# A change to a kernel

A Trainium2 kernel in raw Bass. Each change is traced through the code before it is run; then its result is given, and at the end why.

## The inputs

From the reference program:

~~~python
kernel_name = 'mk_xattn_ffn_d2_seqx_r8_4af31b'
~~~

The reference program's inputs, by name, type and shape:

~~~text
x: float32 [32, 128, 128]
ctx_1024: float32 [32, 120, 128]
L0_xattn_in_proj_weight: float32 [384, 128]
L0_xattn_in_proj_bias: float32 [384]
L0_xattn_out_proj_weight: float32 [128, 128]
L0_xattn_out_proj_bias: float32 [128]
L0_xattn_lambda_q1: float32 [4]
L0_xattn_lambda_k1: float32 [4]
L0_xattn_lambda_q2: float32 [4]
L0_xattn_lambda_k2: float32 [4]
L0_ffn_w_qkv: float32 [128, 384]
L0_ffn_w_o: float32 [128, 128]
L0_ffn_g1: float32 [128]
L0_ffn_b1: float32 [128]
L0_ffn_wg: float32 [128, 8]
L0_ffn_w1: float32 [8, 128, 512]
L0_ffn_bb1: float32 [8, 512]
L0_ffn_w2: float32 [8, 512, 128]
L0_ffn_bb2: float32 [8, 128]
L0_ffn_g2: float32 [128]
L0_ffn_b2: float32 [128]
L1_xattn_Wq: float32 [128, 128]
L1_xattn_bq: float32 [128]
L1_xattn_Wk: float32 [128, 128]
L1_xattn_bk: float32 [128]
L1_xattn_Wv: float32 [128, 128]
L1_xattn_bv: float32 [128]
L1_xattn_Wo: float32 [128, 128]
L1_xattn_bo: float32 [128]
L1_ffn_router_w: float32 [4, 128, 4]
L1_ffn_router_b: float32 [4, 4]
L1_ffn_ln_g: float32 [4, 4, 128]
L1_ffn_ln_b: float32 [4, 4, 128]
L1_ffn_w1: float32 [4, 4, 128, 512]
L1_ffn_b1: float32 [4, 4, 512]
L1_ffn_w2: float32 [4, 4, 512, 128]
L1_ffn_b2: float32 [4, 4, 128]
~~~

## The kernel

This version passes the check below. Parts that the changes do not touch are left out, as marked.

~~~python
from contextlib import ExitStack
import concourse.bass as bass
from concourse import mybir
F32 = mybir.dt.float32
BF16 = mybir.dt.bfloat16
F32R = mybir.dt.float32r
I32 = mybir.dt.int32
ALU = mybir.AluOpType
ACT = mybir.ActivationFunctionType
AX = mybir.AxisListType
P = 128
HEADS = 16
HD = P // HEADS
QUAD = 32
BANK = 512
EPS = 1e-5
LAMBDA_INIT = 0.2
CB = 4
CT = CB * P
NEG = -1.0e30
def after(eng, sem, value):
    if not isinstance(value, int) or value > 0:
        eng.wait_ge(sem, value)
# ... lines 24 to 27 left out
        self.eng, self.sem, self.base, self.n = eng, sem, 0, 0
    def slot(self, base):
        self.base, self.n = base, 0
    def link(self, ins):
        self.n += 1
        ins.then_inc(self.sem, 1)
        self.eng.wait_ge(self.sem, self.base + self.n)
# ... lines 35 to 46 left out
def attention(nc, env, tag, NB, S, NS, causal, diff, norm, d):
# ... lines 48 to 52 left out
    X, H, ident, identb = env.X, env.H, env.ident, env.identb
    VW = QUAD
    QW, KW = nb * P, nb * S
    with ExitStack() as ctx:
        def sb(name, shape, dt=F32):
            return ctx.enter_context(nc.sbuf_tensor(f"{tag}_{name}", shape, dt))
        def ps(name, shape):
            return ctx.enter_context(nc.psum_tensor(f"{tag}_{name}", shape, F32))
        sems = []
        def sem(name):
            sems.append(ctx.enter_context(nc.semaphore(f"{tag}_{name}")))
            return sems[-1]
# ... lines 65 to 68 left out
        NW = nb * (3 if merge else 2 if norm else 1)
        stats = sb("stats", [P, NW, 6])
        mv = sb("mv", [P, 2, NW, 2])
        veps = sb("veps", [P, NW])
        rstd = sb("rstd", [P, 2, NW])
# ... lines 74 to 81 left out
        E = sb("E", [P, 4, 4 * P])
# ... lines 83 to 103 left out
        if route:
            R8 = route["rank"].shape[1]
            hT = sb("hT", [P, QW])
            rw = sb("rw", [P, R8])
# ... lines 108 to 113 left out
            lg = sb("lg", by_expert)
# ... lines 115 to 197 left out
        if route:
# ... lines 199 to 203 left out
            lg_ready = sem("lg_ready")
# ... lines 205 to 240 left out
        def _(sp):
# ... lines 242 to 283 left out
            if route:
                sp.dma_start(rw[:, :], route["rw"]).then_inc(r_in, 16)
# ... lines 286 to 292 left out
            if prep:
                n_parts = 2 * prep["w1"].shape[0]
                sp.dma_start(prep["to"][:, :, 4 * BANK:], prep["bias"]).then_inc(bias_out, 16)
# ... lines 296 to 313 left out
        def _(pool):
# ... lines 315 to 323 left out
            def scatter(n):
                pool.wait_ge(pos_ready, group(n, False) + 1)
                for k in range(nb):
                    for c in range(2):
                        b = nb * n + k
                        nc.gpsimd.indirect_dma_start(route["to"], bass.IndirectOffsetOnAxis(ap=env.pos[:, b, c:c + 1], axis=0),
                                                     H[:, b, :], None).then_inc(env.scattered, 16)
# ... lines 331 to 353 left out
            def add_bias(n):
                pool.wait_ge(xn_ready, n + 1)
                nc.gpsimd.tensor_tensor(X[:, nb * n:nb * n + nb, :], X[:, nb * n:nb * n + nb, :],
                                        bo[:, :].unsqueeze(1).to_broadcast([P, nb, P]), ALU.add).then_inc(bo_added, 1)
# ... lines 358 to 361 left out
            def keys(n, k):
# ... lines 363 to 366 left out
                nc.gpsimd.tensor_tensor(Kbd[:, n % 2, k, :, :], QK[:, n % 3, o:o + S].unsqueeze(1).to_broadcast([P, 4, S]),
                                        mask[:, j:j + 4].unsqueeze(2).to_broadcast([P, 4, S]),
                                        ALU.mult).then_inc(kbd_ready, 1)
            def queries(n, k):
# ... lines 371 to 374 left out
                nc.gpsimd.tensor_tensor(Qbd[:, n % 2, k, :, :], QK[:, n % 3, o:o + P].unsqueeze(1).to_broadcast([P, 4, P]),
                                        mask[:, j:j + 4].unsqueeze(2).to_broadcast([P, 4, P]),
                                        ALU.mult).then_inc(qbd_ready, 1)
# ... lines 378 to 421 left out
        def _(act):
            def source(n):
# ... lines 424 to 426 left out
                nc.scalar.activation(srcT[:, n % 2, :], psS[:, 0:w], ACT.Copy).then_inc(srcT_ready, 1)
            def projections(n):
                act.wait_ge(qk_projected, n + 1)
                after(act, b_full, 8 * (n - 2))
                if causal:
                    nc.scalar.activation(QK[:, n % 3, :], psS[:, 0:QW + KW], ACT.Copy).then_inc(qk_ready, 1)
                    return
                nc.scalar.activation(QK[:, n % 3, QW:QW + KW], psS[:, QW:QW + KW], ACT.Identity, bias=qkb[:, 1:2])
                nc.scalar.activation(QK[:, n % 3, 0:QW], psS[:, 0:QW], ACT.Identity,
                                     bias=qkb[:, 0:1]).then_inc(qk_ready, 1)
            def value_rows(n):
                act.wait_ge(v_projected, n + 1)
                after(act, pv_done, 4 * (n - 2))
                nc.scalar.activation(Va[0:S, n % 3, :, 0:HD], psS[0:S, 0:QW].rearrange("s (h e) -> s h e", e=HD),
                                     ACT.Copy).then_inc(v_ready, 1)
            def maxima(n, k):
# ... lines 443 to 445 left out
                nc.scalar.activation(nMT[:, k, :], bank[:, 0:P], ACT.Copy).then_inc(nmT_ready, 1)
# ... lines 447 to 451 left out
            def values_out(n, k):
                act.wait_ge(pv_done, 4 * n + 2 * k + 2)
                after(act, back_done, 2 * (n - 1) + k + 1)
                nc.scalar.activation(OTs[:, k, :], psO[:, k, :], ACT.Copy).then_inc(ot_ready, 1)
# ... lines 456 to 479 left out
            def route_turned(n):
                act.wait_ge(h_transposed, n + 1)
                after(act, logits_full, n)
                nc.scalar.activation(hT[:, :], psT[:, 0:QW], ACT.Copy).then_inc(hT_ready, 1)
# ... lines 484 to 524 left out
        def _(dve):
# ... lines 526 to 536 left out
            def head_stats(n):
                p = n - 4
                if diff and n in (0, 4):
                    dve.wait_ge(x_rest if n else x_first, 16)
                if merge:
                    dve.wait_ge(x_merged, n + 1)
                statistics(p, HEADN, [X[:, nb * n + k, :] for k in range(nb)], not (merge and has(p + 6)))
            def shifts(p):
                r = p - FIRST
                dve.wait_ge(rstd_ready, r + 1)
                nc.vector.scalar_tensor_tensor(shift[:, r % 2, :], mv[:, r % 2, :, 0], -1.0, rstd[:, r % 2, :],
                                               ALU.mult, ALU.mult).then_inc(shift_ready, 1)
# ... lines 549 to 564 left out
            def tail_att(n, k):
# ... lines 566 to 572 left out
                if not diff:
                    nc.vector.tensor_tensor(att[:, k, :].rearrange("t (n e) -> t n e", e=HD), O[:, :, 0:HD], by,
                                            ALU.mult).then_inc(att_ready, 1)
                    return
                nc.vector.tensor_tensor(pv[:, k, :, :], O[:, :, 0:HD], by, ALU.mult).then_inc(att_step, 1)
# ... lines 578 to 580 left out
                nc.vector.scalar_tensor_tensor(to, two[:, :, 1, :].rearrange("t q (j m) -> t q j m", j=2), nlam[:, 0:1],
                                               two[:, :, 0, :].rearrange("t q (j m) -> t q j m", j=2),
                                               ALU.mult, ALU.add).then_inc(att_ready, 1)
# ... lines 584 to 610 left out
            def route_read(n):
# ... lines 612 to 616 left out
                nc.vector.tensor_copy(lg[:, u:u + nb, :], psT[:, o:o + nb * R8].rearrange("t (j e) -> t j e", e=R8)
                                      ).then_inc(lg_ready, 1)
            def route_pick(q):
# ... lines 620 to 622 left out
                dve.wait_ge(lg_ready, GROUPS[q][-1] + 1)
# ... lines 624 to 636 left out
            def route_count(q):
# ... lines 638 to 642 left out
                link(tt(rk[:, m, :], psT[:, COUNTS:COUNTS + w * R8].rearrange("t (j e) -> t j e", e=R8),
                        env.base[:, :].unsqueeze(1).to_broadcast(many), ALU.add))
                link(tt(env.base[:, :], env.base[:, :], psT[:, TOTALS:TOTALS + R8], ALU.add))
                nc.vector.memset(env.scratch[:, :], 0.0).then_inc(prefix_read, 1)
            def route_place(q):
                link, tt = chain.link, nc.vector.tensor_tensor
                w = nb * len(GROUPS[q])
                m, first = slice(0, w), nb * GROUPS[q][0]
                mine_all = slice(first, first + w)
                for c, mine in ((0, k1), (1, k2)):
                    link(tt(t1[:, m, :], mine[:, m, :], rk[:, m, :], ALU.mult))
# ... lines 654 to 658 left out
                tt(env.wab[:, 1, mine_all], env.wab[:, 0, mine_all], ew[:, m], ALU.mult).then_inc(pos_ready, 1)
            def merge_sum(n):
# ... lines 661 to 663 left out
                for k in range(nb):
                    b = nb * n + k
                    mm = nc.vector.scalar_tensor_tensor(zm[:, n % 2, k, :], ya[:, n % 2, k, 0, :], env.wab[:, 0, b:b + 1], H[:, b, :],
                                                        ALU.mult, ALU.add)
                link(mm)
                for k in range(nb):
                    b = nb * n + k
                    mm = nc.vector.scalar_tensor_tensor(zm[:, n % 2, k, :], ya[:, n % 2, k, 1, :], env.wab[:, 1, b:b + 1],
                                                        zm[:, n % 2, k, :], ALU.mult, ALU.add)
# ... lines 673 to 677 left out
            chain.link(nc.vector.memset(mv[:, :, :, :], 1.0))
            dve.wait_ge(w_in, 16 * n_w)
            chain.link(nc.vector.tensor_scalar(wT[:, 0, :], wT[:, 0, :], SCALE, None, ALU.mult))
            if not causal:
                chain.link(nc.vector.tensor_scalar(qkb[:, 0:1], qkb[:, 0:1], SCALE, None, ALU.mult))
            chain.link(nc.vector.memset(Va[:, :, :, :], 0.0))
            if diff:
                for n in range(2):
                    chain.link(nc.vector.tensor_tensor(lp[:, n, :], lq[:, 2 * n, :], lq[:, 2 * n + 1, :], ALU.mult))
# ... lines 687 to 690 left out
                chain.link(nc.vector.tensor_scalar(bv[:, :], bv[:, :], 1.0 - LAMBDA_INIT, None, ALU.mult))
                chain.link(nc.vector.scalar_tensor_tensor(bv[:, :], bv[:, :], nlam[:, 0:1], bv[:, :],
                                                          ALU.mult, ALU.add))
            nc.vector.memset(Va[:, :, :, HD:HD + 1], 1.0).then_inc(setup_done, 1)
            for p in range(FIRST, LAST):
# ... lines 696 to 708 left out
                if has(p + 4):
                    head_stats(p + 4)
# ... lines 711 to 731 left out
        def _(pe):
            def source(n):
# ... lines 734 to 736 left out
                for k in range(nb):
                    mm = nc.tensor.transpose(psS[:, P * k:P * k + P],
                                             H[:, nb * n + k, :] if causal else xn[:, n % 2, k, :], ident[:, :])
                if not causal:
                    pe.wait_ge(ctx_in[n % 3], 16 * (n // 3 + 1))
                    for k in range(nb):
                        mm = nc.tensor.transpose(psS[:, QW + S * k:QW + S * k + S], cx[0:S, n % 3, k, :],
                                                 ident[0:S, 0:S])
# ... lines 745 to 837 left out
            def back(n, k):
                pe.wait_ge(ot_ready, 2 * n + k + 1)
                for q in range(4):
                    mm = nc.tensor.transpose(psO[:, k, P * q:P * q + P], OTs[:, k, P * q:P * q + P], ident[:, :])
                mm.then_inc(back_done, 1)
            def turn_att(n):
# ... lines 844 to 849 left out
                for k in range(nb):
                    mm = nc.tensor.transpose(psT[:, P * k:P * k + P], att[:, k, :], ident[:, :])
                mm.then_inc(att_transposed, 1)
            def route_turn(n):
# ... lines 854 to 857 left out
                after(pe, lg_ready, min(n, N))
# ... lines 859 to 871 left out
                if has(n):
                    for k in range(nb):
                        mm = nc.tensor.transpose(psT[:, P * k:P * k + P], H[:, nb * n + k, :], ident[:, :])
                    mm.then_inc(h_transposed, 1)
            def route_logits(n):
# ... lines 877 to 880 left out
                for k in range(nb):
                    mm = nc.tensor.matmul(psT[:, o + R8 * k:o + R8 * k + R8], hT[:, P * k:P * k + P], rw[:, :],
                                          start=True, stop=True)
                mm.then_inc(logits_full, 1)
            def project_out(n):
                pe.wait_ge(attT_ready, n + 1)
                if route:
                    after(pe, lg_ready, n - 2)
# ... lines 889 to 932 left out
def mixture(nc, env, tag, E, L, d):
    X, H, ident = env.X, env.H, env.ident
    post = L == 1
    NCH = env.NB // CB
    K = L * NCH
    G = K * E
    FT = 4
    HI, LO = 0, 1
    W1, W2 = 0, 1
    GELU = ACT.Gelu_apprx_tanh if post else ACT.Gelu
    AT = (dict(xT=1, logits=2, pick=3, tanh=4, weigh=5) if post else
          dict(xT=1, logits=1, pick=2, tanh=3, weigh=3))
    with ExitStack() as ctx:
        def sb(name, shape, dt=F32):
            return ctx.enter_context(nc.sbuf_tensor(f"{tag}_{name}", shape, dt))
        def ps(name, shape):
            return ctx.enter_context(nc.psum_tensor(f"{tag}_{name}", shape, F32))
        sems = []
        def sem(name):
            sems.append(ctx.enter_context(nc.semaphore(f"{tag}_{name}")))
            return sems[-1]
        gd = nc.dram_tensor(f"{tag}_gd", (2, E, CT), F32).ap()
        WB = 1 if post else 2
        raw = sb("raw", [P, 2, 2, FT * P])
        ws = sb("ws", [P, WB, E, 2, 2, FT * P], F32R)
        b1 = sb("b1", [P, L * E * FT])
        b2 = sb("b2", [P, L * E])
        rw = sb("rw", [P, L * E])
        rank = sb("rank", [P, E])
        xT = sb("xT", [P, CT])
        xe = sb("xe", [P, 2, 2, CT], F32R)
        lg = sb("lg", [P, CB, E])
# ... lines 965 to 968 left out
        wk = sb("wk", [P, 2, CB, E])
        m1 = sb("m1", [P, CB])
        m2 = sb("m2", [P, CB])
        r1 = sb("r1", [P, CB])
        gap = sb("gap", [P, CB])
        th = sb("th", [P, CB])
# ... lines 975 to 981 stand in the diff
        yT = sb("yT", [P, 2, CT])
        st = sb("st", [P, CB, 6])
        mv = sb("mv", [P, CB, 2])
        veps = sb("veps", [P, CB])
        rstd = sb("rstd", [P, CB])
        z = sb("z", [P, CB, P])
        if post:
            gb = sb("gb", [P, 2, P])
        else:
# ... lines 991 to 996 stand in the diff
        psY = ps("psY", [P, 2, BANK])
        psH = ps("psH", [P, BANK])
        psZ = ps("psZ", [P, BANK])
        c_in = sem("c_in")
        raw_in = [sem("raw_in0"), sem("raw_in1")]
        w_high = sem("w_high")
        w_ready = sem("w_ready")
        b1_full = sem("b1_full")
        b1_ready = sem("b1_ready")
# ... lines 1006 to 1013 stand in the diff
        tanh_ready = sem("tanh_ready")
        comb_ready = sem("comb_ready")
        gd_written = sem("gd_written")
        gs_in = [sem("gs_in0"), sem("gs_in1"), sem("gs_in2")]
        xh_transposed = sem("xh_transposed")
        xhi_ready = sem("xhi_ready")
        xlo_ready = sem("xlo_ready")
        r_full = sem("r_full")
        h_ready = sem("h_ready")
        hlo_ready = sem("hlo_ready")
# ... lines 1024 to 1027 left out
        z_read = sem("z_read")
# ... lines 1029 to 1036 left out
        def layer(n):
            return n // NCH
        def mine(n):
            c = n % NCH
            return slice(CB * c, CB * c + CB)
        def head(n):
            return 0 < n < K
        def prepares(k):
            return not post and layer(k) + 1 < L and 1 <= k % NCH <= E
        def folded(k):
            return E * (layer(k) + 1) + min(k % NCH, E) if layer(k) + 1 < L else L * E
        @block.sync
        def _(sp):
            def load_expert(m):
                after(sp, w_ready, 2 * (m - 1))
                if not post:
                    after(sp, b1_ready, m - 1)
                sp.dma_start(raw[:, m % 2, W1, :], d["w1"][m]).then_inc(raw_in[m % 2], 16)
                sp.dma_start(raw[:, m % 2, W2, :].rearrange("p (t m) -> p t m", t=FT),
# ... lines 1056 to 1066 left out
            sp.dma_start(rw[:, :], d["rw"]).then_inc(c_in, 16)
# ... lines 1068 to 1072 left out
            else:
                sp.dma_start(lng[:, :], d["lng"]).then_inc(c_in, 16)
                sp.dma_start(lnb[:, :], d["lnb"]).then_inc(c_in, 16)
                sp.dma_start(rb[:, :], d["rb"].partition_broadcast(P)).then_inc(c_in, 16)
# ... lines 1077 to 1083 left out
            for k in range(K):
                l, c = k // NCH, k % NCH
                if c < E and l + 1 < L:
                    load_expert((l + 1) * E + c)
                if k + 1 < K:
# ... lines 1089 to 1091 left out
                if not post and l == L - 1 and c > 0:
# ... lines 1093 to 1095 left out
            if not post:
                sp.wait_ge(x_out, NCH)
                sp.dma_start(d["out"][CB * (NCH - 1):CB * NCH].rearrange("b t m -> t b m"),
                             X[:, CB * (NCH - 1):CB * NCH, :]).then_inc(out_written, 16)
                sp.wait_ge(out_written, 16 * NCH)
        @block.gpsimd
        def _(pool):
# ... lines 1103 to 1105 left out
            def col(t):
                return t.unsqueeze(2).to_broadcast([P, CB, E])
            def rstds(n):
                pool.wait_ge(stats_ready, n + 1)
                link(tt(veps[:, :], mv[:, :, 1], env.eps[:, 0:1].to_broadcast([P, CB]), ALU.add))
                ins = tt(rstd[:, :], veps[:, :], env.minus_half[:, 0:1].to_broadcast([P, CB]), ALU.pow)
# ... lines 1112 to 1115 left out
            def normalize(n):
                rstds(n)
                after(pool, xh_transposed, n)
                link(tt(z[:, :, :], H[:, mine(n), :], mv[:, :, 0:1].to_broadcast([P, CB, P]), ALU.subtract))
                tt(z[:, :, :], z[:, :, :], rstd[:, :].unsqueeze(2).to_broadcast([P, CB, P]),
                   ALU.mult).then_inc(xh_ready, 1)
            def route_weigh(n):
# ... lines 1123 to 1125 left out
                link(ts(wa[:, :], th[:, :], 0.5, 0.5, ALU.mult, ALU.add))
                link(ts(wb[:, :], th[:, :], -0.5, 0.5, ALU.mult, ALU.add))
                link(tt(wk[:, 0, :, :], k1[:, :, :], col(wa[:, :]), ALU.mult))
                link(tt(wk[:, 1, :, :], k2[:, :, :], col(wb[:, :]), ALU.mult))
# ... lines 1130 to 1136 left out
            def split_expert(m, which):
                l, e = m // E, m % E
                src, to = raw[:, m % 2, which, :], ws[:, l % 2, e, which, :, :]
                if which == W1:
                    pool.wait_ge(raw_in[m % 2], 32 * (m // 2 + 1))
                    after(pool, expert_done, (l - 1) * NCH * E)
                    pool.wait_ge(w_ready, 2 * m)
                    link(tt(wt[:, :], src, lng[:, m:m + 1].to_broadcast([P, FT * P]), ALU.mult))
                    src = wt[:, :]
                tt(to[:, HI, :], src, env.zero[:, 0:1].to_broadcast([P, FT * P]), ALU.add).then_inc(w_high, 1)
                pool.wait_ge(w_high, 2 * m + which + 1)
                tt(to[:, LO, :], src, to[:, HI, :], ALU.subtract).then_inc(w_ready, 1)
            def affine(k):
                pool.wait_ge(zn_ready, k + 1)
                for n, op in ((0, ALU.mult), (1, ALU.add)):
                    link(tt(z[:, :, :], z[:, :, :], gb[:, n, :].unsqueeze(1).to_broadcast([P, CB, P]), op))
                tt(X[:, mine(k), :], X[:, mine(k), :], z[:, :, :], ALU.add).then_inc(x_out, 1)
            def residual(k):
                pool.wait_ge(z_read, k + 1)
                tt(X[:, mine(k), :], X[:, mine(k), :], H[:, mine(k), :], ALU.add).then_inc(x_out, 1)
            def tail(k, step):
# ... lines 1158 to 1161 left out
                if not post and step == 2 and layer(k) == L - 1:
                    residual(k)
            if not post:
                normalize(0)
            pool.wait_ge(c_in, 16 * n_c)
            route_weigh(0)
            if not post:
                for which in (W1, W2):
                    split_expert(E - 1, which)
            for k in range(K):
                n = k + 1
                for e in range(E):
# ... lines 1174 to 1183 stand in the diff
                        tail(k - 1, e)
            for g in (G - 2, G - 1):
                add_expert(g)
            for step in range(E):
                tail(K - 1, step)
# ... lines 1189 to 1200 stand in the diff
            def head_xh(n):
                act.wait_ge(xh_transposed, n + 1)
                high_part(n, psZ)
            def head_tanh(n):
                act.wait_ge(gap_ready, n + 1)
                nc.scalar.activation(th[:, :], gap[:, :], ACT.Tanh, scale=0.5).then_inc(tanh_ready, 1)
            def gelus(g, f):
                l, e = g // (E * NCH), g % E
# ... lines 1209 to 1221 stand in the diff
            for k in range(K):
                n = k + 1
                for e in range(E):
                    g = k * E + e
                    if not post and k == 0:
                        act.wait_ge(b1_ready, e + 1)
                    elif not post and e == 0 and k % NCH == 0:
                        act.wait_ge(b1_ready, (layer(k) + 1) * E)
# ... lines 1230 to 1236 stand in the diff
                    gelus(g, 1)
                    if e == AT["xT"] and head(n):
                        head_x(n)
                    gelus(g, 2)
                    gelus(g, 3)
        @block.vector
        def _(dve):
            chain = Chain(dve, dve_chain)
            link = chain.link
            def col(t):
                return t.unsqueeze(2).to_broadcast([P, CB, E])
            def row(t):
                return t.unsqueeze(1).to_broadcast([P, CB, E])
            def split_weights(m):
                dve.wait_ge(raw_in[m % 2], 32 * (m // 2 + 1))
                if not post:
                    link(nc.vector.tensor_scalar(wt[:, :], raw[:, m % 2, W1, :], lng[:, m:m + 1], None, ALU.mult))
                for which, src in ((W1, raw[:, m % 2, W1, :] if post else wt[:, :]), (W2, raw[:, m % 2, W2, :])):
                    nc.vector.tensor_copy(ws[:, 0, m, which, HI, :], src).then_inc(w_high, 1)
                    dve.wait_ge(w_high, 2 * m + which + 1)
                    nc.vector.tensor_tensor(ws[:, 0, m, which, LO, :], src, ws[:, 0, m, which, HI, :],
                                            ALU.subtract).then_inc(w_ready, 1)
            def whole_bias(m, bank):
                dve.wait_ge(b1_full, m + 1)
                nc.vector.tensor_tensor(b1f[:, FT * m:FT * m + FT], b1[:, FT * m:FT * m + FT], bank[:, 0:FT],
                                        ALU.add).then_inc(b1_ready, 1)
            def head_stats(n):
                for j in range(CB):
                    mm = nc.vector.bn_stats(st[:, j, :], H[:, CB * (n % NCH) + j, :])
                link(mm)
                apart(nc, env)
                for j in range(CB):
                    mm = nc.vector.bn_aggr(mv[:, j, :], st[:, j, :])
                mm.then_inc(stats_ready, 1)
            def head_low(n):
                dve.wait_ge(xhi_ready, n + 1)
                bank = psH if post else psZ
                nc.vector.tensor_tensor(xe[:, n % 2, LO, :], bank[:, :], xe[:, n % 2, HI, :],
                                        ALU.subtract).then_inc(xlo_ready, 1)
            def head_logits(n):
                dve.wait_ge(logits_full, n + 1)
                full = psH[:, 0:CB * E].rearrange("t (j e) -> t j e", e=E)
# ... lines 1279 to 1288 stand in the diff
                for src, top, mask in ((lg, m1, k1), (l2, m2, k2)):
                    if src is l2:
                        link(nc.vector.scalar_tensor_tensor(l2[:, :, :], k1[:, :, :], 3.0 * NEG, lg[:, :, :],
                                                            ALU.mult, ALU.add))
                    link(nc.vector.tensor_reduce(top[:, :], src[:, :, :], AX.X, ALU.max))
                    link(nc.vector.tensor_tensor(t1[:, :, :], src[:, :, :], col(top[:, :]), ALU.is_ge))
                    link(nc.vector.tensor_tensor(t1[:, :, :], t1[:, :, :], row(rank[:, :]), ALU.mult))
                    link(nc.vector.tensor_reduce(r1[:, :], t1[:, :, :], AX.X, ALU.max))
                    link(nc.vector.tensor_tensor(mask[:, :, :], t1[:, :, :], col(r1[:, :]), ALU.is_equal))
# ... lines 1298 to 1304 stand in the diff
                at = layer(k) * E + e
                dve.wait_ge(gs_in[g % 3], 16 * (g // 3 + 1))
                dve.wait_ge(expert_done, g + 1)
                if e > 0:
                    after(dve, y_summed, k * (E - 1) + max(e - 2, 0))
                else:
                    after(dve, z_full, k - 1)
                to = yg[:, e % 2, :] if e else yT[:, k % 2, :]
                nc.vector.scalar_tensor_tensor(to, psY[:, g % 2, :], b2[:, at:at + 1], gs[:, g % 3, :],
                                               ALU.add, ALU.mult).then_inc(yg_ready, 1)
            def finish(k):
                dve.wait_ge(z_full, k + 1)
                zz = psZ[:, :].rearrange("t (j m) -> t j m", m=P)
                if not post:
                    nc.vector.tensor_tensor(H[:, mine(k), :], H[:, mine(k), :], zz, ALU.add).then_inc(z_read, 1)
                    return
                after(dve, x_out, k)
                nc.vector.tensor_tensor(z[:, :, :], H[:, mine(k), :], zz, ALU.add).then_inc(z_read, 1)
                dve.wait_ge(z_read, k + 1)
# ... lines 1324 to 1326 left out
                apart(nc, env)
                for j in range(CB):
                    mm = nc.vector.bn_aggr(mv[:, j, :], st[:, j, :])
                mm.then_inc(stats_ready, 1)
            def finish_norm(k):
                dve.wait_ge(rstd_ready, k + 1)
                for j in range(CB):
# ... lines 1334 to 1346 stand in the diff
            if not post:
                whole_bias(1, psZ)
            for k in range(K):
                n = k + 1
                for e in range(E):
                    g = k * E + e
                    if post and k == 0 and e + 2 < E:
                        split_weights(e + 2)
                    if e == 2 and k > 0:
                        finish(k - 1)
                    hidden_low(g, 0)
                    if e == 2 and head(n) and post:
                        head_low(n)
                    if e == AT["pick"] and head(n):
# ... lines 1361 to 1370 stand in the diff
                    if e == 0 and k > 0 and prepares(k - 1):
                        whole_bias(folded(k - 1) - 1, psZ)
                    hidden_low(g, 3)
                    if g == 0 and not post:
                        split_weights(2)
                    if not post and g in (0, 1):
                        whole_bias(g + 2, psZ)
                    if g > 0:
                        weigh_expert(g - 1)
            weigh_expert(G - 1)
            finish(K - 1)
            if post:
# ... lines 1383 to 1396 stand in the diff
                for j in range(CB):
                    mm = nc.tensor.matmul(psH[:, E * j:E * j + E], xT[:, P * j:P * j + P], rw[:, l * E:l * E + E],
                                          start=True, stop=True)
# ... lines 1400 to 1406 stand in the diff
            def bias_fold(m, bank):
                pe.wait_ge(raw_in[m % 2], 32 * (m // 2 + 1))
                after(pe, b1_ready, m)
                for f in range(FT):
                    mm = nc.tensor.matmul(bank[:, f:f + 1], raw[:, m % 2, W1, P * f:P * f + P], lnb[:, m:m + 1],
                                          start=True, stop=True)
                mm.then_inc(b1_full, 1)
            def three_passes(out, stationary, moving, start, stop):
                nc.tensor.matmul(out, stationary(HI), moving(HI), start=start, stop=False)
                nc.tensor.matmul(out, stationary(LO), moving(HI), start=False, stop=False)
                return nc.tensor.matmul(out, stationary(HI), moving(LO), start=False, stop=stop)
            def step(g):
                if g < G:
                    k, e = g // E, g % E
                    l = layer(k)
                    if k % NCH == 0:
                        pe.wait_ge(w_ready, 2 * (l * E + e + 1))
                    if e == 0:
                        pe.wait_ge(xhi_ready, k + 1)
                        pe.wait_ge(xlo_ready, k + 1)
                if g > 0:
                    i = g - 1
                    ko, eo = i // E, i % E
# ... lines 1430 to 1436 stand in the diff
                        if f == 0:
                            after(pe, yg_ready, i - 1)
                        pe.wait_ge(hlo_ready, FT * i + f + 1)
                        mm = three_passes(psY[:, i % 2, :], lambda part: ws[:, lo % 2, eo, W2, part, P * f:P * f + P],
                                          lambda part: hp[:, i % 2, part, f, :], f == 0, f == FT - 1)
                if g > 0:
# ... lines 1443 to 1465 stand in the diff
                pe.wait_ge(xlo_ready, 1)
                bias_fold(1, psZ)
            for k in range(K):
                n = k + 1
# ... lines 1470 to 1489 stand in the diff
        stage.close()
        clear(nc, sems)
def experts(nc, env, tag, E, T, d):
    ident = env.ident
    FT = 4
    HI, LO = 0, 1
    WB, XB = 4, 3
    WIDE = 4 * BANK + 2 * FT
    PER = env.NB // CB
    BLOCKS = PER * E + T - 2 * PER
    with ExitStack() as ctx:
        def sb(name, shape, dt=F32):
            return ctx.enter_context(nc.sbuf_tensor(f"{tag}_{name}", shape, dt))
        def ps(name, shape):
            return ctx.enter_context(nc.psum_tensor(f"{tag}_{name}", shape, F32))
        sems = []
        def sem(name):
            sems.append(ctx.enter_context(nc.semaphore(f"{tag}_{name}")))
            return sems[-1]
        ws = sb("ws", [P, WB, WIDE], F32R)
        xin = sb("xin", [P, XB, CB, P])
        xe = sb("xe", [P, 2, 2, CT], F32R)
        h32 = sb("h32", [P, FT, CT])
        hp = sb("hp", [P, 2, 2, FT, CT], F32R)
        yT = sb("yT", [P, 2, CT])
        yr = sb("yr", [P, 2, CT])
# ... lines 1516 to 1524 left out
        psR = ps("psR", [P, FT, BANK])
        psY = ps("psY", [P, 2, BANK])
        psX = ps("psX", [P, BANK])
        psZ = ps("psZ", [P, BANK])
# ... lines 1529 to 1532 left out
        xhi_ready = sem("xhi_ready")
        xlo_ready = sem("xlo_ready")
        r_full = sem("r_full")
        h_ready = sem("h_ready")
        hlo_ready = sem("hlo_ready")
# ... lines 1538 to 1576 left out
        def _(act):
            def high_part(t):
                act.wait_ge(x_turned, t + 1)
                after(act, r_full, FT * (t - 1))
                nc.scalar.activation(xe[:, t % 2, HI, :], psX[:, :], ACT.Copy).then_inc(xhi_ready, 1)
            def gelus(t, f):
                bias = ws[:, t % WB, 4 * BANK + f:4 * BANK + f + 1].bitcast(F32)
                act.wait_ge(r_full, FT * t + f + 1)
                after(act, hlo_ready, FT * (t - 1) + f + 1)
                nc.scalar.activation(h32[:, f, :], psR[:, f, :], ACT.Gelu_apprx_tanh, bias=bias)
                after(act, tile_done, t - 1)
                nc.scalar.activation(hp[:, t % 2, HI, f, :], psR[:, f, :], ACT.Gelu_apprx_tanh,
                                     bias=bias).then_inc(h_ready, 1)
            high_part(0)
            for t in range(T):
                for f in range(FT):
                    gelus(t, f)
                    if f == 0 and t + 1 < T:
                        high_part(t + 1)
        @block.vector
        def _(dve):
            chain = Chain(dve, dve_chain)
            link, tt = chain.link, nc.vector.tensor_tensor
            def bc(ap, shape, at):
                return ap.unsqueeze(at).to_broadcast(shape)
            def low_part(t):
                dve.wait_ge(xhi_ready, t + 1)
                tt(xe[:, t % 2, LO, :], psX[:, :], xe[:, t % 2, HI, :], ALU.subtract).then_inc(xlo_ready, 1)
            def hidden_low(t, f):
                dve.wait_ge(h_ready, FT * t + f + 1)
                tt(hp[:, t % 2, LO, f, :], h32[:, f, :], hp[:, t % 2, HI, f, :], ALU.subtract).then_inc(hlo_ready, 1)
            def outputs_biased(t):
                dve.wait_ge(tile_done, t + 1)
                after(dve, y_turned, t - 1)
                nc.vector.tensor_scalar(yT[:, t % 2, :], psY[:, t % 2, :],
                                        ws[:, t % WB, 4 * BANK + FT:4 * BANK + FT + 1].bitcast(F32), None,
                                        ALU.add).then_inc(yT_ready, 1)
            def outputs_read(t):
                dve.wait_ge(y_turned, t + 1)
                after(dve, y_out[t % 2], 16 * (t // 2))
                nc.vector.tensor_copy(yr[:, t % 2, :], psZ[:, :]).then_inc(yr_ready, 1)
# ... lines 1618 to 1624 left out
            link(tt(over[:, :, :], bc(tiles[:, :], [P, E, E], 1), incl, ALU.mult))
# ... lines 1626 to 1628 left out
            link(tt(past[:, :, :], past[:, :, :], bc(tiles[:, :], [P, T, E], 1), ALU.mult))
            link(nc.vector.tensor_reduce(gone[:, :], past[:, :, :], AX.X, ALU.add))
            link(tt(gone[:, :], tau, gone[:, :], ALU.subtract))
            link(nc.vector.scalar_tensor_tensor(block_of[:, :], whose[:, :], float(PER), gone[:, :], ALU.mult, ALU.add))
# ... lines 1633 to 1636 left out
            for t in range(T + 1):
                for f in range(FT):
# ... lines 1639 to 1648 left out
        def _(pe):
            def part(t, at):
                return lambda k, f: ws[:, t % WB, at + BANK * k + P * f:at + BANK * k + P * f + P]
            def three_passes(out, stationary, moving, start, stop):
                nc.tensor.matmul(out, stationary(HI), moving(HI), start=start, stop=False)
                nc.tensor.matmul(out, stationary(LO), moving(HI), start=False, stop=False)
                return nc.tensor.matmul(out, stationary(HI), moving(LO), start=False, stop=stop)
            def rows_turned(t):
                pe.wait_ge(x_in[t % XB], 16 * (t // XB + 1))
                after(pe, xlo_ready, t)
                for j in range(CB):
                    mm = nc.tensor.transpose(psX[:, P * j:P * j + P], xin[:, t % XB, j, :], ident[:, :])
                mm.then_inc(x_turned, 1)
            def back(t):
                pe.wait_ge(yT_ready, t + 1)
                after(pe, yr_ready, t)
                for j in range(CB):
                    mm = nc.tensor.transpose(psZ[:, P * j:P * j + P], yT[:, t % 2, P * j:P * j + P], ident[:, :])
                mm.then_inc(y_turned, 1)
            def step(t):
                if t < T:
                    pe.wait_ge(w_in[t % WB], 16 * (t // WB + 1))
                    pe.wait_ge(xhi_ready, t + 1)
                    pe.wait_ge(xlo_ready, t + 1)
                for f in range(FT):
                    if t < T:
                        after(pe, h_ready, FT * (t - 1) + f + 1)
                        w1 = part(t, 0)
                        three_passes(psR[:, f, :], lambda k: w1(k, f), lambda k: xe[:, t % 2, k, :], True,
                                     True).then_inc(r_full, 1)
                    if t > 0:
# ... lines 1680 to 1683 left out
                        pe.wait_ge(hlo_ready, FT * i + f + 1)
                        mm = three_passes(psY[:, i % 2, :], lambda k: w2(k, f), lambda k: hp[:, i % 2, k, f, :], f == 0,
                                          f == FT - 1)
# ... lines 1687 to 1698 left out
def build(nc, a, NB, S):
    with ExitStack() as ctx:
        env = Env()
        env.NB = NB
        env.X = ctx.enter_context(nc.sbuf_tensor("X", [P, NB, P], F32))
        env.H = ctx.enter_context(nc.sbuf_tensor("H", [P, NB, P], F32))
        env.ident = ctx.enter_context(nc.sbuf_tensor("ident", [P, P], F32))
        env.identb = ctx.enter_context(nc.sbuf_tensor("identb", [P, P], BF16))
# ... lines 1707 to 1718 left out
        rows = nc.dram_tensor("rows", (blocks, P, CT), F32).ap()
        parts8 = nc.dram_tensor("parts8", (E8, P, 4 * BANK + 8), F32).ap()
        const_in = ctx.enter_context(nc.semaphore("const_in"))
        with nc.Block() as block:
            @block.sync
            def _(sp):
                sp.dma_start(env.ident[:, :], a["c_ident"]).then_inc(const_in, 16)
# ... lines 1726 to 1732 left out
        attention(nc, env, "xa0", NB, S, 2 * HEADS, False, True, False, dict(
            wide, x=a["x"], ctx=a["ctx"], w=a["xa0_w"], qkb=a["xa0_qkb"], bv=a["xa0_bv"], bo=a["xa0_bo"],
            lam=[a[f"lam{n}"] for n in range(4)], prep=dict(w1=a["m0_w1"], w2=a["m0_w2"], bias=a["m0_bias"], to=parts8,
                                                            rows=rows)))
        attention(nc, env, "sa", NB, P, HEADS, True, False, True, dict(
            narrow, sel=a["c_selw"], w=a["sa_w"], cm=a["c_cm"], part_of=a["c_part_of"], gb=a["sa_gb"],
            route=dict(rw=a["m0_rw"], rank=a["c_rank8"], tri=a["c_tri"], base=a["c_base8"], b2=a["m0_b2"], lay=a["c_lay8"],
# ... lines 1740 to 1744 left out
        mixture(nc, env, "m1", a["c_rank4"].shape[1], a["m1_b2"].shape[1] // a["c_rank4"].shape[1], dict(
            {n: a[f"m1_{n}"] for n in ("w1", "w2", "b1", "b2", "rw", "lng", "lnb", "rb")},
            rank=a["c_rank4"], out=a["out"]))
def constants(NP, NB, S):
    bf = mybir.dt.np(BF16)
    r = NP.arange
    c = {"ident": NP.eye(P, dtype="float32"), "identb": NP.eye(P).astype(bf),
         "eps": NP.full((P, 1), EPS, "float32"), "minus_half": NP.full((P, 1), -0.5, "float32"),
# ... lines 1753 to 1764 left out
    c["tri"] = NP.stack([r(P)[None, :] > r(P)[:, None], NP.ones((P, P))], 1).astype(bf)
    first = r(8) * NB * P
    c["base8"] = NP.broadcast_to(first[None], (P, 8)).astype("float32")
    lay = [first, r(8) * CT, (r(8)[None, :] <= r(8)[:, None]).ravel(), r(2 * NB // CB + 7)]
# ... lines 1769 to 1772 left out
def kernel(**inputs):
# ... lines 1774 to 1778 left out
    NB, T, D = i["x"].shape
    S = i["ctx_1024"].shape[1]
    L, E4, _, F = i["L1_ffn_w1"].shape
# ... lines 1782 to 1784 left out
    arr = {
# ... lines 1786 to 1800 left out
        "m1_w1": i["L1_ffn_w1"].reshape(L * E4, D, F), "m1_w2": i["L1_ffn_w2"].reshape(L * E4, F, D),
        "m1_b2": i["L1_ffn_b2"].reshape(L * E4, D).T, "m1_b1": i["L1_ffn_b1"].reshape(L * E4 * F // P, P).T,
        "m1_rw": i["L1_ffn_router_w"].transpose(1, 0, 2).reshape(D, L * E4),
        "m1_lng": i["L1_ffn_ln_g"].reshape(L * E4, D).T, "m1_lnb": i["L1_ffn_ln_b"].reshape(L * E4, D).T,
        "m1_rb": i["L1_ffn_router_b"].reshape(L * E4),
# ... lines 1806 to 1815 left out
~~~

## The check

Each version is built for the chip and then run in the instruction-level simulator with its race detector on. The run must end, and the outputs must be finite and agree with the reference within bounds. A version can fail by a data race, a semaphore race, a deadlock, NaN or inf, wrong values, a read of memory that it has not written, or a refusal by the build. The simulator fills memory that was never written with NaN and refuses most reads of bytes that still belong to an earlier tile.

## Change 1, to the kernel above

~~~diff
--- before.py
+++ after.py
@@ -975,7 +975,6 @@
         wa = sb("wa", [P, CB])
         wb = sb("wb", [P, CB])
         comb = sb("comb", [P, E, CB])
-        h32 = sb("h32", [P, FT, CT])
         hp = sb("hp", [P, 2, 2, FT, CT], F32R)
         gs = sb("gs", [P, 3, CT])
         yg = sb("yg", [P, 2, CT])
@@ -991,6 +990,10 @@
             lng = sb("lng", [P, L * E])
             lnb = sb("lnb", [P, L * E])
             rb = sb("rb", [P, L * E])
+            ones = sb("ones", [P, P])
+            cs = sb("cs", [P, L * E])
+            sigma = sb("sigma", [P, CB])
+            lm = sb("lm", [P, CB, E])
             wt = sb("wt", [P, FT * P])
             b1f = sb("b1f", [P, L * E * FT])
         psR = ps("psR", [P, FT, BANK])
@@ -1006,8 +1009,10 @@
         stats_ready = sem("stats_ready")
         rstd_ready = sem("rstd_ready")
         xh_ready = sem("xh_ready")
-        x_transposed = sem("x_transposed")
         xT_ready = sem("xT_ready")
+        ones_ready = sem("ones_ready")
+        cs_full = sem("cs_full")
+        cs_ready = sem("cs_ready")
         logits_full = sem("logits_full")
         lg_ready = sem("lg_ready")
         gap_ready = sem("gap_ready")
@@ -1174,10 +1179,12 @@
                     g = k * E + e
                     if g > 1 and (g - 2) % E > 0:
                         add_expert(g - 2)
-                    if e == 0 and not post and head(n):
-                        normalize(n)
+                    if g == 0 and head(1):
+                        normalize(1)
                     if e == AT["weigh"] and head(n):
                         route_weigh(n)
+                    if e == 3 and head(n + 1):
+                        normalize(n + 1)
                     if prepares(k) and e >= 2:
                         split_expert(folded(k) - 1, W1 if e == 2 else W2)
                     if k > 0:
@@ -1189,12 +1196,9 @@
         @block.scalar
         def _(act):
             def head_x(n):
-                act.wait_ge(x_transposed, n + 1)
+                act.wait_ge(xh_transposed, n + 1)
                 after(act, logits_full, n)
-                nc.scalar.activation(xT[:, :], psH[:, :], ACT.Copy).then_inc(xT_ready, 1)
-                if post:
-                    act.wait_ge(x_transposed, n + 1)
-                    high_part(n, psH)
+                nc.scalar.activation(xT[:, :], psZ[:, :], ACT.Copy).then_inc(xT_ready, 1)
             def high_part(n, bank):
                 after(act, r_full, FT * E * (n - 1))
                 nc.scalar.activation(xe[:, n % 2, HI, :], bank[:, :], ACT.Copy).then_inc(xhi_ready, 1)
@@ -1209,13 +1213,11 @@
                 at = (l * E + e) * FT + f
                 bias = b1[:, at:at + 1] if post else b1f[:, at:at + 1]
                 act.wait_ge(r_full, FT * g + f + 1)
-                after(act, hlo_ready, FT * (g - 1) + f + 1)
-                nc.scalar.activation(h32[:, f, :], psR[:, f, :], GELU, bias=bias)
                 after(act, expert_done, g - 1)
-                nc.scalar.activation(hp[:, g % 2, HI, f, :], psR[:, f, :], GELU, bias=bias).then_inc(h_ready, 1)
+                nc.scalar.activation(hp[:, g % 2, HI, f, :], psR[:, f, :], GELU, bias=bias)
+                nc.scalar.activation(psR[:, f, :], psR[:, f, :], GELU, bias=bias).then_inc(h_ready, 1)
+            head_xh(0)
             head_x(0)
-            if not post:
-                head_xh(0)
             act.wait_ge(c_in, 16 * n_c)
             if post:
                 head_tanh(0)
@@ -1230,7 +1232,7 @@
                     gelus(g, 0)
                     if g == 0 and not post:
                         head_tanh(0)
-                    if e == 3 and head(n) and not post:
+                    if e == 1 and head(n):
                         head_xh(n)
                     if e == AT["tanh"] and head(n):
                         head_tanh(n)
@@ -1279,10 +1281,14 @@
                 if post:
                     nc.vector.tensor_copy(lg[:, :, :], full).then_inc(lg_ready, 1)
                 else:
-                    l = layer(n)
-                    nc.vector.tensor_tensor(lg[:, :, :], full,
-                                            rb[:, l * E:l * E + E].unsqueeze(1).to_broadcast([P, CB, E]),
-                                            ALU.add).then_inc(lg_ready, 1)
+                    mine_l = slice(E * layer(n), E * layer(n) + E)
+                    dve.wait_ge(xh_ready, n + 1)
+                    link(nc.vector.tensor_tensor(sigma[:, :], veps[:, :], rstd[:, :], ALU.mult))
+                    link(nc.vector.tensor_tensor(lm[:, :, :], mv[:, :, 0:1].to_broadcast([P, CB, E]), row(cs[:, mine_l]),
+                                                 ALU.mult))
+                    link(nc.vector.tensor_tensor(lm[:, :, :], lm[:, :, :], row(rb[:, mine_l]), ALU.add))
+                    link(nc.vector.tensor_tensor(lg[:, :, :], full, col(sigma[:, :]), ALU.mult))
+                    nc.vector.tensor_tensor(lg[:, :, :], lg[:, :, :], lm[:, :, :], ALU.add).then_inc(lg_ready, 1)
             def route_pick(n):
                 dve.wait_ge(lg_ready, n + 1)
                 after(dve, comb_ready, n)
@@ -1298,7 +1304,7 @@
                 nc.vector.tensor_tensor(gap[:, :], m1[:, :], m2[:, :], ALU.subtract).then_inc(gap_ready, 1)
             def hidden_low(g, f):
                 dve.wait_ge(h_ready, FT * g + f + 1)
-                nc.vector.tensor_tensor(hp[:, g % 2, LO, f, :], h32[:, f, :], hp[:, g % 2, HI, f, :],
+                nc.vector.tensor_tensor(hp[:, g % 2, LO, f, :], psR[:, f, :], hp[:, g % 2, HI, f, :],
                                         ALU.subtract).then_inc(hlo_ready, 1)
             def weigh_expert(g):
                 k, e = g // E, g % E
@@ -1334,13 +1340,15 @@
                     mm = nc.vector.tensor_scalar(z[:, j, :], z[:, j, :], mv[:, j, 0:1], rstd[:, j:j + 1],
                                                  ALU.subtract, ALU.mult)
                 mm.then_inc(zn_ready, 1)
-            if not post:
-                head_stats(0)
+            head_stats(0)
+            nc.vector.memset(ones[:, :], 1.0).then_inc(ones_ready, 1)
             dve.wait_ge(c_in, 16 * n_c)
             split_weights(0)
             if not post:
                 whole_bias(0, psH)
             head_low(0)
+            dve.wait_ge(cs_full, 1)
+            nc.vector.tensor_copy(cs[:, :], psH[:, 0:L * E]).then_inc(cs_ready, 1)
             head_logits(0)
             route_pick(0)
             split_weights(1)
@@ -1361,10 +1369,12 @@
                         head_logits(n)
                         route_pick(n)
                     hidden_low(g, 1)
-                    if e == 3 and head(n) and not post:
+                    if e == 1 and head(n):
                         head_low(n)
-                    if e == 0 and head(n) and not post:
-                        head_stats(n)
+                    if g == 0 and head(1):
+                        head_stats(1)
+                    if e == 3 and head(n + 1):
+                        head_stats(n + 1)
                     if e == 3 and post and k > 0:
                         finish_norm(k - 1)
                     hidden_low(g, 2)
@@ -1383,14 +1393,14 @@
                 finish_norm(K - 1)
         @block.tensor
         def _(pe):
-            def head_x(n):
-                after(pe, lg_ready, n)
-                for j in range(CB):
-                    mm = nc.tensor.transpose(psH[:, P * j:P * j + P], H[:, CB * (n % NCH) + j, :], ident[:, :])
-                mm.then_inc(x_transposed, 1)
+            def sums():
+                pe.wait_ge(ones_ready, 1)
+                nc.tensor.matmul(psH[:, 0:L * E], ones[:, :], rw[:, :], start=True, stop=True).then_inc(cs_full, 1)
+                pe.wait_ge(cs_ready, 1)
             def head_logits(n):
                 l = layer(n)
                 pe.wait_ge(xT_ready, n + 1)
+                after(pe, lg_ready, n)
                 if post:
                     pe.wait_ge(xhi_ready, n + 1)
                     pe.wait_ge(xlo_ready, n + 1)
@@ -1400,7 +1410,9 @@
                 mm.then_inc(logits_full, 1)
             def head_xh(n):
                 pe.wait_ge(xh_ready, n + 1)
-                after(pe, z_read, n - 1)
+                after(pe, z_read, n - 2)
+                if n > 1:
+                    pe.wait_ge(b1_ready, folded(n - 2))
                 for j in range(CB):
                     mm = nc.tensor.transpose(psZ[:, P * j:P * j + P], z[:, j, :], ident[:, :])
                 mm.then_inc(xh_transposed, 1)
@@ -1430,7 +1442,7 @@
                     lo = layer(ko)
                 for f in range(FT):
                     if g < G:
-                        after(pe, h_ready, FT * (g - 1) + f + 1)
+                        after(pe, hlo_ready, FT * (g - 1) + f + 1)
                         three_passes(psR[:, f, :], lambda part: ws[:, l % 2, e, W1, part, P * f:P * f + P],
                                      lambda part: xe[:, k % 2, part, :], True, True).then_inc(r_full, 1)
                     if g > 0:
@@ -1443,23 +1455,22 @@
                     mm.then_inc(expert_done, 1)
             def back(k):
                 pe.wait_ge(y_summed, (k + 1) * (E - 1))
-                if not post:
-                    n = min(k + 1, K - 1)
-                    pe.wait_ge(xhi_ready, n + 1)
-                    pe.wait_ge(xlo_ready, n + 1)
-                    pe.wait_ge(b1_ready, folded(k))
+                n = min(k + 2, K - 1)
+                pe.wait_ge(xT_ready, n + 1)
+                pe.wait_ge(xhi_ready, n + 1)
+                pe.wait_ge(xlo_ready, n + 1)
+                pe.wait_ge(b1_ready, folded(k))
                 after(pe, z_read, k)
                 for j in range(CB):
                     mm = nc.tensor.transpose(psZ[:, P * j:P * j + P], yT[:, k % 2, P * j:P * j + P], ident[:, :])
                 mm.then_inc(z_full, 1)
-            head_x(0)
-            if not post:
-                head_xh(0)
+            head_xh(0)
             pe.wait_ge(c_in, 16 * n_c)
             if not post:
                 pe.wait_ge(xT_ready, 1)
                 bias_fold(0, psH)
                 pe.wait_ge(b1_ready, 1)
+            sums()
             head_logits(0)
             pe.wait_ge(lg_ready, 1)
             if not post:
@@ -1470,20 +1481,21 @@
                 for e in range(E):
                     g = k * E + e
                     step(g)
-                    if not post and g in (0, 1):
+                    if g in (0, 1):
+                        pe.wait_ge(xT_ready, g + 1)
+                        pe.wait_ge(xhi_ready, g + 1)
+                        pe.wait_ge(xlo_ready, g + 1)
                         bias_fold(g + 2, psZ)
-                    if e == 2 and head(n) and not post:
-                        pe.wait_ge(b1_ready, E)
+                    if e == 0 and head(n):
+                        if k == 0:
+                            pe.wait_ge(b1_ready, 3)
                         head_xh(n)
-                    if e == 0 and head(n):
-                        head_x(n)
                     if e == AT["logits"] and head(n):
                         head_logits(n)
                     if e == 1 and k > 0:
                         back(k - 1)
                     if e == 3 and prepares(k):
-                        pe.wait_ge(xlo_ready, n + 1)
-                        pe.wait_ge(xhi_ready, n + 1)
+                        after(pe, z_read, k)
                         bias_fold(folded(k) - 1, psZ)
             step(G)
             back(K - 1)
~~~

### Trace

1. The hunks, in diff order.
- `h32` is removed (FT×CT×4 = 8 KiB per partition). `ones`, `cs`, `sigma`, `lm` are added, under 1 KiB together.
- Semaphore `x_transposed` goes; `ones_ready`, `cs_full`, `cs_ready` come.
- Pool: `normalize(1)` at g=0, `normalize(n + 1)` at e=3.
- ACT: `head_x` copies `psZ` rather than `psH` into `xT`; `gelus` writes `hp` HI, then the gelu in place in `psR`; `head_xh` moves to e=1.
- DVE: logits are rebuilt from `sigma`, `mv`, `cs`, `rb`; `hidden_low` reads `psR`; the `head_stats` and `head_low` calls move; `cs` is copied from `psH`.
- PE: `sums` is added; `head_xh` moves to e=0 with new waits; `step` waits on `hlo_ready`; `back` and `bias_fold` get new waits.

2. Which branch runs? The only printed `mixture` call is "m1", given `lng`, `lnb` and `rb`, which exist only with `post` false. So `post` is False. E=4 from `rank4`; AT is xT=1, logits=1, pick=2, tanh=3, weigh=3. Names defined only in the non-post branch (`ones`, `cs`) exist.

3. Algebra. `xT` now holds the normalised rows z=(x−mean)·rstd, transposed. `sigma = veps*rstd` is sqrt(var+eps), so sigma·(z·rw) = (x−mean)·rw. `lm` adds mean·cs + rb, and `sums` gives cs, the column sums of `rw`, on all partitions since the stationary operand is all ones. The total is x·rw + rb, the old value up to rounding.

4. `cs`: does DVE read its own copy too early? `tensor_copy(cs...).then_inc(cs_ready, 1)` is not followed by a DVE wait. PE does `pe.wait_ge(cs_ready, 1)` before `head_logits(0)`, and DVE's `dve.wait_ge(logits_full, n + 1)` precedes the `lm` product. Closed through PE. `psH` holds in turn bias 0 (`b1_ready` 1 waited), the sums (`cs_ready` waited), then logits; later logits wait `after(pe, lg_ready, n)`. `ones` is written before `ones_ready`, and `rw` is under `c_in`.

5. `psR` in place. `hp` HI is written first, then `psR`, with `h_ready` on the second activation. The Trainium skill's PSUM page has ScalarE's queue as strict FIFO, so `h_ready` on the second covers the first too; `experts` relies on the same two-activation completion shape for `h32`. DVE reads `psR` after `h_ready`, with one PSUM input, which is legal. PE overwrites bank f of expert g only after `hlo_ready` reaches 4(g−1)+f+1, for g=5, f=2: 19, exactly the read of (4,2). ACT's lost `hlo_ready` wait guarded `h32`, which is gone; `hp` reuse is held by `after(act, expert_done, g - 1)`.
Could the earlier wait hang PE? The same iteration already waited on the same number for the second matmul; it only moves up within that f.

6. Statistics reuse. `head_stats(n+1)` overwrites `mv` at e=3 of k=n−1. `head_logits(n)` on DVE is at e=2, earlier in the queue, and linked through its `mv` and `sigma` reads; its `xh_ready` n+1 wait proves that Pool finished with `mv`. Pool rewrites `veps`, `rstd` for n+1 only after `stats_ready` n+2, which follows those reads. For n=1 the call is at g=0, after the prologue's `head_logits(0)`. `z` is held by `after(pool, xh_transposed, n)`.
H freshness: for the next layer `head_stats(k+2)` needs `finish(k+2-NCH)`; `finish(k-1)` is at e=2. Weights are prepared at k%NCH = 1 to 4, so NCH is at least 5 and the needed finish is at k−3 or earlier.

7. `psZ` by hand on PE.
- Prologue: xh(0). `xT_ready` 1, then `xlo_ready` 1 (which implies xhi), precede `bias_fold(1)`.
- g=0: `bias_fold(2)` waits `b1_ready` 2; then `b1_ready` 3 precedes xh(1).
- g=1: xT, xhi, xlo all ≥2, then `bias_fold(3)`.
- k=1, e=0: xh(2) waits `b1_ready` folded(0)=4. e=1: `back(0)` waits xT, xhi, xlo ≥3. e=3: `z_read` 1, then `bias_fold(4)`.
- k=2, e=0: xh(3) waits `z_read` 1 and `b1_ready` 5.
- Last: `back(K-2)` waits K of each; after that `back(K-1)` waits `z_read` K−1.
Every PE overwrite is behind all readers.

8. Does any of these waits form a cycle? At g=0 PE waits `b1_ready` 3; DVE gives it after `hidden_low(0,3)` and `split_weights(2)`, needing only step(0), `bias_fold(2)` and a load gated by `w_ready` 2. `xh_ready` 2 needs Pool past `split_expert(3)`, whose `w_ready` 6 comes from that same DVE split, and `stats_ready` 2, given at g=0. At g=1 PE waits `xT_ready` 2 and `xlo_ready` 2: ACT reaches `head_x(1)` after gelus(1,1), DVE `head_low(1)` after `hidden_low(1,1)`, both fed by step(1). At k=2, e=0, `b1_ready` 5 comes after `hidden_low(8,2)`, fed by step(8). Pool's e=3 normalise feeds PE's next e=0; it waits only on e=0 transposes and DVE's e=3 statistics. No cycle.

9. Two readers of `psZ`: can ACT's `head_x(n)` and DVE's `head_low(n)` overlap? For n=0 DVE first passes `whole_bias(0)`, whose `b1_full` lies behind PE's `xT_ready` wait, so they are ordered. For n≥1, ACT does gelus(g,1) then reads `psZ` for `xT`; DVE does `hidden_low(g,1)` after that same gelu, then reads `psZ`. No semaphore orders these two reads. The Trainium skill's PSUM page states that even two reads by different engines on one bank and quadrant collide. By rate, ACT's copy takes about (172+512)/1.2 = 570 ns from that gelu, and DVE's `hidden_low` from PSUM about (120+512)/0.96 = 658 ns before `head_low` starts, so the expected timing separates them narrowly. No bytes are changed by either, so no value depends on the order. This stays open as a hazard of timing, not of data.

10. Weighing. Values, statistics reuse, bank overwrites and waits all close. The riskiest new access is the in-place `psR` gelu; PE's next overwrite of that bank is held behind DVE's read of it by `after(pe, hlo_ready, FT * (g - 1) + f + 1)`. The one residue is the read-read meeting on `psZ`, which would show as a bank conflict if caught. Since it is between reads and spaced by `hidden_low`, a pass is the likelier forecast, with B as the alternative.

Verdict before the run: it passes the check (chance of passing: 66 in 100).

### Result

The version failed with a data race.

~~~text
PsumBankConflict: PSUM bank conflict (core 0): DVE READ(m1_psZ) and the earlier Activation READ(m1_psZ) both use PSUM bank 7, partitions 0-31, and nothing orders them: the earlier instruction is Activation instruction #1446 and engine DVE is only synchronized with Activation instructions through #1445.
Prior Instruction I-25200 : ACT Activation wait:S[m1_logits_full]>=1 out=[dt.float32@m1_xT_set:[[512, 128], [1, 512]]] in=[dt.float32@m1_psZ_set:[[512, 128], [1, 512]], 0, 1, 0] func=ActivationFunctionType.Copy  update:S[m1_xT_ready]++1
Current Instruction I-27579 : DVE TensorTensor wait:S[m1_xhi_ready]>=2 out=[dt.float32r@m1_xe_set+1536:[[2048, 128], [1, 512]]] in=[dt.float32@m1_psZ_set:[[512, 128], [1, 512]], dt.float32r@m1_xe_set+1024:[[2048, 128], [1, 512]]] op=AluOpType.subtract  update:S[m1_xlo_ready]++1
~~~

## Trying a fix

Step 9 found this pair: Activation #1446, `head_x`'s copy of `m1_psZ`, against DVE's subtract in `head_low(1)`, synchronized only through #1445. `head_low` must also wait for `xT_ready` n+1, whose increment completes that copy; its own `xhi_ready` wait cannot cover it.

~~~diff
--- before.py
+++ after.py
@@ -1273,4 +1273,5 @@
             def head_low(n):
                 dve.wait_ge(xhi_ready, n + 1)
+                dve.wait_ge(xT_ready, n + 1)
                 bank = psH if post else psZ
                 nc.vector.tensor_tensor(xe[:, n % 2, LO, :], bank[:, :], xe[:, n % 2, HI, :],
~~~

The new wait puts both ACT reads of `psZ` before the DVE read for every n. ACT reaches `head_x(n)` after `gelus(g, 1)`, needing only `xh_transposed` n+1 and the earlier `logits_full` n, so no cycle appears. PE already waits for `xT_ready`, `xhi_ready` and `xlo_ready` before rewriting the bank. The remaining risk is a later fault in the new statistics or bank schedule which this early stop hid; recounting finds none. Chance of passing: 86 in 100.

The patched version passed the check.

The pass confirms that the `xT_ready` wait in `head_low` orders the two reads for every n that the check runs, and that no fault hidden behind the first one shows; the patched version was not run on a chip. It cures the fault. It gives up only the freedom of `head_low(n)` to start before `head_x(n)` has completed. No other printed place needs the same wait: the later `psZ` overwrites already stand behind both readers.

## Why change 1 failed

Two engines that access one PSUM bank and quadrant must be ordered, reads included. The rule comes from the message and agrees with the Trainium skill's PSUM page. Before the change `head_x` read `psH`, so `high_part` was ACT's only read of `psZ` there, and the `xhi_ready` wait covered it.

That page measures colliding ScalarE and VectorE reads as an error with mostly wrong data. Whether these two would overlap on a chip was not run.

The trace in hindsight. Step 9 found the exact pair and wrote "No semaphore orders these two reads", then left it open only as "a hazard of timing, not of data". Two things were assumed. One is that estimated durations can stand in for an order. The check tests ordering, and nothing in the code enforces the small margin between 570 ns and 658 ns. The other is "no value depends on the order": the page that step 9 cites says that colliding readers mostly get wrong data, so the sentence does not hold for a chip when the reads overlap.

Step 10 repeats it with "if caught" and "Since it is between reads". The printed `xhi_ready` wait in `head_low`, set against the later `head_x` at `AT["xT"]` = 1, was enough to forecast the failure.

Step 9's n=0 case is right: `bias_fold(0, psH)` follows `xT_ready`, and `whole_bias(0, psH)` waits for it. Step 7's account of the PE overwrites and step 8's finding of no cycle also hold, and the patched version rests on both.

To carry over. When a change moves an engine's access to a PSUM bank and quadrant that another engine also accesses, check that one of the two accesses is ordered after the other one itself, not only after an earlier instruction on its queue. Two unordered reads by different engines count as a conflict too, and estimated durations are no ordering.
